# A change to a kernel

A Trainium2 kernel in raw Bass for eight cores. Each change is traced through the code before it is run; then its result is given, and at the end why.

## The inputs

From the reference program:

~~~python
kernel_name = 'mk_adaln_d1_jaxref_r8_c58ec4'
~~~

The reference program's inputs, by name, type and shape, before any split over the cores:

~~~text
L0_attn_x: float32 [8, 512, 128]
L0_attn_wq: float32 [1024, 128]
L0_attn_wk: float32 [1024, 128]
L0_attn_wv: float32 [1024, 128]
L0_attn_wo: float32 [128, 1024]
L0_ffn_g_shared: float32 [128]
L0_ffn_W1_s: float32 [2, 128, 512]
L0_ffn_b1_s: float32 [2, 512]
L0_ffn_W2_s: float32 [2, 512, 128]
L0_ffn_b2_s: float32 [2, 128]
L0_ffn_g_routed: float32 [128]
L0_ffn_W1_r: float32 [8, 128, 512]
L0_ffn_b1_r: float32 [8, 512]
L0_ffn_W2_r: float32 [8, 512, 128]
L0_ffn_b2_r: float32 [8, 128]
L0_ffn_centroids: float32 [128, 8]
L0_c: float32 [8, 128]
L0_wmod: float32 [128, 768]
~~~

## The kernel

This version passes the check below. Parts that the changes do not touch are left out, as marked.

~~~python
from contextlib import ExitStack
import concourse.bass as bass
from concourse import mybir
F32 = mybir.dt.float32
F32R = mybir.dt.float32r
ACT = mybir.ActivationFunctionType
ALU = mybir.AluOpType
AX = mybir.AxisListType
CORES = 8
P = 128
SEQ, C = 512, 128
CHUNKS, DH = 16, 64
PAIRS = CHUNKS // 2
GT = SEQ // CHUNKS
NPOS = GT * CHUNKS
GROUPS = SEQ // GT
QUADS, GQ = SEQ // P, P // GT
IT = NPOS // P
KQ = GQ * IT
TILES = QUADS * KQ
E_S, E_R, HID = 2, 8, 512
E = E_S + E_R
HT = HID // P
TOPK = 2
EPS_LN = 1e-5
EPS_RMS = float(2.0 ** -23)
EULER = 2.718281828459045
RING_S, RING_T, RING_P = 3, 2, 6
RING_H, RING_G, RING_Y, RING_W = 2, 4, 3, 2
EARLY = 7
T_LAG = 5
QK_AT, V_AT, Y_AT = (0, 3, 8, 11), (6, 14), (13, 15, 15, 15)
QK_OUT, QK_LO, V_OUT = 0, 1, 0
PV_AT = (13, 13, 13, 13, 17, 17, 17, 17)
O_AT = 18
TAIL, LAST_TAIL = 32, 77
LAST = 97
HALF_SEQ = SEQ // 2
E_HALVED = E_S + 1
UNITS = ([(e, h, t, HALF_SEQ) for t in (0, HALF_SEQ) for e in range(E_HALVED) for h in range(HT)]
         + [(e, h, 0, SEQ) for e in range(E_HALVED, E) for h in range(HT)])
NU, NA = len(UNITS), E_HALVED * HT
MOD_AT, MOD_STEP, SPLIT_AT, LATE_SPLIT_AT, WARM, KEEP_WARM = 3, 2, 14, 49, 16, 4
FIRST_V_AT = (1, 2)
A_AT = (67, 74, 75) + tuple(range(77, 97))
ROUTE_STEP = 13
W2_LAG, SEL, Y_LAG, END = 4, -3, 5, 9
GATES_AT = NA + 9
SUMS = 1 + E_R
LOW = 32
def end_of(s):
    return NA + (E_S + s) * HT - 1
def sum_of(e):
    return max(0, e - E_S + 1)
def chain(eng, sem):
    seen = [0]
    def link(ins):
        seen[0] += 1
        ins.then_inc(sem, 1)
        eng.wait_ge(sem, seen[0])
    return link
def program(nc, dram):
    with ExitStack() as ctx:
        sem = lambda name: ctx.enter_context(nc.semaphore(name))
        sb = lambda name, shape, dt=F32: ctx.enter_context(nc.sbuf_tensor("t_" + name, shape, dt))
        psum = lambda name: ctx.enter_context(nc.psum_tensor(name, [P, 512], F32))
        ident, lower = sb("ident", [P, P]), sb("lower", [P, E_R, E_R])
        x, hT, hTq = sb("x", [P, QUADS, C]), sb("hT", [P, QUADS, P]), sb("hTq", [P, QUADS, P])
        mod = sb("mod", [P, 4, C])
        modT = sb("modT", [P, 3])
# ... lines 71 to 73 left out
        b1, b2T, cent, g2 = sb("b1", [P, E * HT]), sb("b2T", [P, E]), sb("cent", [P, E_R]), sb("g2", [P, 2])
        b2s = sb("b2s", [P, 1])
# ... lines 76 to 81 left out
        Q, KH, KL = (sb(name, [P, 2, GQ, NPOS], F32R) for name in ("Q", "KH", "KL"))
        V = sb("V", [P, 2, GQ, IT, DH])
        prob = sb("prob", [P, RING_P, NPOS])
        PT = sb("PT", [P, GQ, IT, NPOS])
        O = sb("O", [P, PAIRS, P])
# ... lines 87 to 91 left out
        neg_logit, score = sb("neg_logit", [P, QUADS, E_R]), sb("score", [P, QUADS, E_R])
        total, rank, gate = sb("total", [P, 1]), sb("rank", [P, E_R]), sb("gate", [P, QUADS, E_R])
        higher, same = sb("higher", [P, E_R, E_R]), sb("same", [P, E_R, E_R])
        gT, sel = sb("gT", [P, SEQ], F32R), sb("sel", [P, E_R, P], F32R)
        GH, GL = KH[:, 1], KL[:, 1]
        part, acc = PT[:, 1, 0:3, :], PT[:, 1, 3, :]
        w_late = (Q[:, 0], KH[:, 0], KL[:, 0])
        W_PARTS = ("w1H", "w1L", "w2H", "w2L")
        def weights(name, e):
            return w_early[name][:, e, :] if e < EARLY else w_late[e - EARLY][:, W_PARTS.index(name), :]
        bank_s = [psum("bank_s%d" % i) for i in range(RING_S)]
        bank_t = [psum("bank_t%d" % i) for i in range(RING_T)]
        bank_o, bank_qkv, bank_yu = psum("bank_o"), psum("bank_qkv"), psum("bank_yu")
        VW = IT * DH
        ps_y, ps_u = bank_yu[:, 0:C], bank_yu[:, C:2 * C]
        first_k, first_q = (bank_s[0], bank_s[1], bank_s[2], bank_qkv), (bank_yu, bank_o)
        first_v = (bank_t[1][:, 0:VW], bank_t[1][:, VW:2 * VW], bank_o[:, 0:VW], bank_o[:, VW:2 * VW])
        ps_mod, ps_modT, ps_z = bank_yu, bank_t[1][:, 0:2], bank_t[0]
        bank_h, bank_y = (bank_s[0], bank_s[1]), (bank_t[0], bank_t[1], bank_o)
        bank_g, bank_x, bank_back = (bank_qkv, bank_s[2]), bank_yu, (bank_yu, bank_s[0])
        c_loaded, small_loaded = sem("c_loaded"), sem("small_loaded")
        wmod_loaded = [sem("wmod_loaded%d" % i) for i in range(2)]
        x_loaded = [sem("x_loaded%d" % q) for q in range(QUADS)]
# ... lines 115 to 117 left out
        const_ready, exp_c, silu_ready, modT_done, modT_ready, mod_done, mod_out, wo_ready = map(sem, (
            "const_ready", "exp_c", "silu_ready", "modT_done", "modT_ready", "mod_done", "mod_out", "wo_ready"))
# ... lines 120 to 129 left out
            "unT_done", "un_hi", "un_lo", "logit_done", "logit_out", "score_exp", "cent_ready"))
        w_split, h_done, g_ready, g_hi, g_lo, w2_done, y_gated, acc_done = map(sem, (
            "w_split", "h_done", "g_ready", "g_hi", "g_lo", "w2_done", "y_gated", "acc_done"))
        gate_ready, gT_done, gT_zero, gT_hi, gT_lo, sel_ready, gate_done, gate_out, back_done, res_ready, stored = map(sem, (
            "gate_ready", "gT_done", "gT_zero", "gT_hi", "gT_lo", "sel_ready", "gate_done", "gate_out", "back_done",
            "res_ready", "stored"))
        dve_chain, pool_chain = sem("dve_chain"), sem("pool_chain")
        HALF = (slice(0, DH), slice(DH, P))
        def wait(eng, s, count):
            if count > 0:
                eng.wait_ge(s, count)
        def by_group(rows, bank):
            return bank[rows, :].rearrange("p (c g t) -> p c g t", c=4, g=GQ)
        def into_groups(buf, rows, par, half, odd):
            v = buf[rows, par, :, :].rearrange("p g (c o t) -> p o c g t", o=2, t=GT)
            return v[:, odd, 4 * half:4 * half + 4]
        def o_half(m, p, odd):
            slot = (2 * p + m) % GQ
            return (O[HALF[odd], :, slot * GT:(slot + 1) * GT],
                    bank_o[HALF[m], :].rearrange("p (c o t) -> p o c t", o=2, t=GT)[:, odd])
        def qk_bank(quad, f):
            return first_q[f - 2] if quad == 0 else bank_qkv
        def v_bank(quad, slot):
            return first_v[slot] if quad == 0 else bank_qkv[:, slot % 2 * VW:(slot % 2 + 1) * VW]
        def tail_quad(k, offset):
            if k == LAST_TAIL + offset:
                return QUADS - 1
            q, r = divmod(k - TAIL - offset, KQ)
            return q if r == 0 and 0 <= q < QUADS - 1 else None
        def units_at(k):
            return [A_AT.index(k)] if k in A_AT else []
        def g_buffer(u):
            return prob[:, (TILES + u % RING_G) % RING_P, 0:UNITS[u][3]]
        LATE_UNITS = range(len(A_AT), NU + END)
        def pe_qk(pe, quad, f):
            w, half = (wk, wq)[f // 2], f % 2
            if quad == 0:
                pe.wait_ge(wq_loaded, 16)
            else:
                if quad > 1 or f > 1:
                    pe.wait_ge(v_ready, GQ * quad + f - f % 2)
                if f % 2:
                    pe.wait_ge(part_lo, 2 * (4 * quad + f))
            pe.wait_ge(*((h_ready, quad + 1) if f < 2 else (hq_ready, quad + 1)))
            for c in range(4):
                pair = 4 * half + c
                mm = pe.matmul(qk_bank(quad, f)[:, c * P:(c + 1) * P], w[:, pair * P:(pair + 1) * P], (hT, hTq)[f // 2][:, quad, :],
                               start=True, stop=True)
            mm.then_inc(qk_done, 1)
        def pe_first_k(pe, n):
            half, odd = divmod(n, 2)
            if odd == 0:
                pe.wait_ge(wk_loaded[half], 16)
            pe.wait_ge(h_ready, 1)
            for c in range(4):
# ... lines 185 to 217 left out
        def pe_turn(pe, k):
            kt = k - T_LAG
            if 0 <= kt < TILES:
# ... lines 221 to 224 left out
                pe.wait_ge(p_scaled, kt + 1)
                wait(pe, t_out, kt - RING_T + 1)
                for a in range(IT):
                    mm = pe.transpose(bank_t[kt % RING_T][:, a * P:(a + 1) * P],
                                      prob[:, kt % RING_P, a * P:(a + 1) * P], ident[:])
                mm.then_inc(t_done, 1)
        def pe_values(pe, k):
            quad, kq = divmod(k, KQ)
            if quad + 1 < QUADS and kq in V_AT:
                for slot in range(2):
                    pe_v(pe, quad + 1, 2 * V_AT.index(kq) + slot)
        def pe_products(pe, k):
            for j, at in enumerate(PV_AT):
                p, r = divmod(k - at, 8)
                if r == 0 and 0 <= p < GROUPS // 2:
                    pe_pv(pe, p, j)
        def pe_project(pe, k):
            quad, kq = divmod(k, KQ)
            if quad + 1 < QUADS and kq in QK_AT:
                pe_qk(pe, quad + 1, QK_AT.index(kq))
        def pe_out(pe, k):
            quad, kq = k // KQ - 1, k % KQ
            if not (kq in Y_AT and 0 <= quad < QUADS):
                return
            last = quad == QUADS - 1
            if kq == Y_AT[0]:
                pe.wait_ge(o_dve, 4 * (quad + 1))
                pe.wait_ge(o_act, 4 * (quad + 1))
                wait(pe, logit_out, quad)
                pe.wait_ge(wo_ready, 2)
            for c in range(PAIRS):
                if kq == Y_AT[0 if last else c // 2]:
                    mm = pe.matmul(ps_y, O[:, c, :], wo[:, c * C:(c + 1) * C], start=(c == 0), stop=(c == PAIRS - 1),
                                   skip_group_check=True)
            if kq == Y_AT[0 if last else -1]:
                mm.then_inc(y_done, 1)
        def pe_tail(pe, k):
            quad = tail_quad(k, 6)
            if quad is not None:
                pe.wait_ge(un_ready, quad + 1)
                wait(pe, logit_out, quad)
                pe.transpose(ps_u, unq[:], ident[:]).then_inc(unT_done, 1)
            quad = tail_quad(k, 9)
            if quad is not None:
                if quad == 0:
                    pe.wait_ge(cent_ready, 1)
                pe.wait_ge(un_lo, quad + 1)
                cols = slice(quad * P, (quad + 1) * P)
                for n, (un, ce) in enumerate(((unH, centH), (unL, centH), (unH, centL))):
                    mm = pe.matmul(ps_u[:, 0:E_R], un[:, cols], ce[:], start=(n == 0), stop=(n == 2),
                                   skip_group_check=True)
                mm.then_inc(logit_done, 1)
        def pe_slot(pe, k):
            pe_score(pe, k)
# ... lines 279 to 286 left out
        def pe_pv(pe, p, j):
# ... lines 288 to 299 left out
            if j == 7:
                mm.then_inc(pv_done, 1)
        def pe_unit(pe, u):
            if u < NU:
                e, h, t0, n = UNITS[u]
                if h == 0:
                    pe.wait_ge(w_split, 2 * e + 1)
                if u == 0:
                    pe.wait_ge(exp_done, TILES)
                    pe.wait_ge(un_lo, HALF_SEQ // P)
                if u == NA:
                    pe.wait_ge(un_lo, QUADS)
                wait(pe, g_ready, u - RING_H + 1)
                for n_pass, (w, un) in enumerate((("w1H", unH), ("w1H", unL), ("w1L", unH))):
                    mm = pe.matmul(bank_h[u % RING_H][:, 0:n], weights(w, e)[:, h * P:(h + 1) * P], un[:, t0:t0 + n],
                                   start=(n_pass == 0), stop=(n_pass == 2))
                mm.then_inc(h_done, 1)
                if u == GATES_AT:
                    pe.wait_ge(gate_ready, QUADS)
                    for q in range(QUADS):
                        mm = pe.transpose(bank_x[0:E_R, q * P:(q + 1) * P], gate[:, q, :], ident[:])
                    mm.then_inc(gT_done, 1)
            for s in range(1, SUMS):
                if u == end_of(s) - SEL:
                    if s == 1:
                        pe.wait_ge(gT_lo, 1)
                        pe.wait_ge(sel_ready, 1)
                    wait(pe, gate_out, s - 2)
                    pe.matmul(bank_g[s % 2][:], sel[:, s - 1, :], gT[:], start=True, stop=True).then_inc(gate_done, 1)
            v = u - W2_LAG
            if 0 <= v < NU:
                e, h, t0, n = UNITS[v]
                s = sum_of(e)
                first = h == 0 and (s or e == 0)
                closes = h == HT - 1 and (s or e == E_S - 1)
                if v == 0:
                    pe.wait_ge(t_out, TILES)
                if first and s == 2:
                    pe.wait_ge(o_act, 2 * (GROUPS // 2))
                    pe.wait_ge(o_dve, 2 * (GROUPS // 2))
                if first:
                    wait(pe, y_gated, s - RING_Y + 1)
                if h == 0:
                    pe.wait_ge(w_split, 2 * e + 2)
                pe.wait_ge(g_lo, v + 1)
                for n_pass, (w, g) in enumerate((("w2H", GH), ("w2H", GL), ("w2L", GH))):
                    mm = pe.matmul(bank_y[s % RING_Y][:, t0:t0 + n], weights(w, e)[:, h * P:(h + 1) * P],
                                   g[:, v % RING_G, 0:n], start=bool(first and n_pass == 0),
                                   stop=bool(closes and n_pass == 2), skip_group_check=True)
                mm.then_inc(w2_done, 1)
        def back_at(q):
            return bank_back[q // 2][:, q % 2 * P:(q % 2 + 1) * P]
        def pe_back(pe):
            pe.wait_ge(gT_lo, 1)
            pe.wait_ge(acc_done, E_R - 1)
            pe.wait_ge(g_ready, NU)
            last = part[:, (SUMS - 1) % 3, :]
            for q in range(QUADS):
                pe.matmul(back_at(q), acc[:, q * P:(q + 1) * P], ident[:], start=(q % 2 == 0), stop=False,
                          is_transpose=True, skip_group_check=True)
            pe.wait_ge(y_gated, SUMS)
            for q in range(QUADS):
                mm = pe.matmul(back_at(q), last[:, q * P:(q + 1) * P], ident[:], start=False, stop=True,
                               is_transpose=True, skip_group_check=True)
                if q % 2:
                    mm.then_inc(back_done, 1)
        def act_qk(act, quad, f):
            for odd in range(2):
                act.wait_ge(qk_done, 4 * quad + f - 1)
                act.activation(into_groups((KH, Q)[f // 2], HALF[0], quad % 2, f % 2, odd),
                               by_group(HALF[odd], qk_bank(quad, f)), ACT.Copy).then_inc(part_hi, 1)
        def act_score(act, k):
            if k < TILES:
                act.wait_ge(max_done, k + 1)
                wait(act, t_done, k - RING_P + 1)
                r = k % RING_P
                act.activation(prob[:, r, :], bank_s[k % RING_S][:], ACT.Exp, bias=nmax[:, r:r + 1],
                               accum_out=den[:, r:r + 1]).then_inc(exp_done, 1)
        def act_project(act, k):
            quad, kq = divmod(k - QK_OUT, KQ)
            if 0 <= quad and quad + 1 < QUADS and kq in QK_AT:
                act_qk(act, quad + 1, QK_AT.index(kq))
        def act_turn(act, k):
            kt = k - T_LAG
            if 0 <= kt < TILES:
                g, i = divmod(kt, IT)
                act.wait_ge(t_done, kt + 1)
                if i == 0:
                    wait(act, pv_done, g // 2 - 1)
                act.activation(PT[:, g % GQ, :, i * P:(i + 1) * P],
                               bank_t[kt % RING_T][:].rearrange("p (a q) -> p a q", a=IT), ACT.Copy).then_inc(t_out, 1)
        def act_out(act, k):
            p, r = divmod(k - O_AT, 8)
# ... lines 393 to 398 left out
        def act_first_k(act, n):
            act.wait_ge(first_k_done, n + 1)
            act.activation(into_groups(KH, slice(0, P), 0, *divmod(n, 2)), by_group(slice(0, P), first_k[n]), ACT.Copy
                           ).then_inc(part_hi, 1)
        def act_slot(act, k):
# ... lines 404 to 412 left out
            if quad is not None:
                act.wait_ge(unT_done, quad + 1)
                act.activation(unH[:, quad * P:(quad + 1) * P], ps_u, ACT.Copy).then_inc(un_hi, 1)
            if k == TILES + 1:
                act.preload_act_table_set("gelu_and_others")
            for u in units_at(k):
                act_unit(act, u)
        def act_unit(act, u):
            if u < NU:
# ... lines 422 to 424 left out
                act.wait_ge(h_done, u + 1)
                wait(act, g_lo, u - RING_G + 1)
                b = e * HT + h
                act.activation(g_buffer(u), bank_h[u % RING_H][:, 0:n], ACT.Gelu, bias=b1[:, b:b + 1]
                               ).then_inc(g_ready, 1)
            v = u - 1
            if 0 <= v < NU:
                n = UNITS[v][3]
                if v == 0:
                    act.wait_ge(s_done, TILES)
                wait(act, w2_done, v - RING_G + 1)
                act.wait_ge(g_ready, v + 1)
                act.activation(GH[:, v % RING_G, 0:n], g_buffer(v), ACT.Copy).then_inc(g_hi, 1)
            if u == GATES_AT + 1:
                act.wait_ge(gT_done, 1)
                act.wait_ge(gT_zero, 1)
                act.activation(gT[0:E_R, :], bank_x[0:E_R, :], ACT.Copy).then_inc(gT_hi, 1)
        def dve_qk(dve, quad, f, odd):
            dve.wait_ge(part_hi, 2 * (4 * quad + f) + odd + 1)
            hi, lo = ((KH, KL), (Q, Q))[f // 2]
            dve.tensor_tensor(into_groups(lo, HALF[f // 2], quad % 2, f % 2, odd), by_group(HALF[odd], qk_bank(quad, f)),
                              into_groups(hi, HALF[0], quad % 2, f % 2, odd), ALU.subtract).then_inc(part_lo, 1)
        def dve_first_k(dve, n):
            dve.wait_ge(part_hi, n + 1)
            dve.tensor_tensor(into_groups(KL, slice(0, P), 0, *divmod(n, 2)), by_group(slice(0, P), first_k[n]),
                              into_groups(KH, slice(0, P), 0, *divmod(n, 2)), ALU.subtract).then_inc(part_lo, 1)
        def dve_v(dve, quad, slot):
            dve.wait_ge(v_done, GQ * quad + slot - slot % 2 + 2)
            wait(dve, pv_done, 2 * (quad - 2) + slot // 2 + 1)
            dve.tensor_copy(V[:, quad % 2, slot, :, :], v_bank(quad, slot).rearrange("p (a d) -> p a d", d=DH)
                            ).then_inc(v_ready, 1)
        def dve_slot(dve, link, k):
            p, r = divmod(k - O_AT, 8)
            if r == 0 and 0 <= p < GROUPS // 2:
                dve.wait_ge(pv_done, p + 1)
                wait(dve, y_done, p // 2)
                for odd in range(2):
                    o, sums = o_half(0, p, odd)
# ... lines 463 to 540 left out
        def dve_route(dve, link, quad, step):
# ... lines 542 to 557 left out
            if step == 3:
                link(dve.scalar_tensor_tensor(out=rank[:], in0=rank[:], scalar=TOPK - 0.5, in1=mine, op0=ALU.is_lt,
                                              op1=ALU.mult))
                dve.tensor_scalar(gate[:, quad, :], rank[:], total[:], None, ALU.mult).then_inc(gate_ready, 1)
        def dve_unit(dve, u):
            v = u - 1
            if 0 <= v < NU:
                n = UNITS[v][3]
                dve.wait_ge(g_hi, v + 1)
                dve.tensor_tensor(GL[:, v % RING_G, 0:n], g_buffer(v), GH[:, v % RING_G, 0:n], ALU.subtract
                                  ).then_inc(g_lo, 1)
            if u == GATES_AT + 2:
                dve.wait_ge(gT_hi, 1)
                dve.tensor_tensor(gT[LOW:LOW + E_R, :], bank_x[0:E_R, :], gT[0:E_R, :], ALU.subtract).then_inc(gT_lo, 1)
            for s in range(SUMS):
                if s and u == end_of(s) + Y_LAG - 1:
                    dve.wait_ge(gate_done, s)
                    wait(dve, acc_done, max(s - 3, s // 3))
                    dve.tensor_scalar(part[:, s % 3, :], bank_g[s % 2][:], modT[:, 2:3], None, ALU.mult
                                      ).then_inc(gate_out, 1)
                if u == end_of(s) + Y_LAG:
                    dve.wait_ge(w2_done, end_of(s) + 1)
                    out, y = part[:, s % 3, :], bank_y[s % RING_Y][:]
                    if s == 0:
                        ins = dve.tensor_scalar(out, y, b2s[:], modT[:, 2:3], ALU.add, ALU.mult)
                    else:
                        dve.wait_ge(gate_out, s)
                        ins = dve.scalar_tensor_tensor(out=out, in0=y, scalar=b2T[:, E_S + s - 1:E_S + s], in1=out,
                                                       op0=ALU.add, op1=ALU.mult)
                    ins.then_inc(y_gated, 1)
        def split_step(pool, i):
            e, step = divmod(i, 5)
            w1, w2 = raw[:, e % RING_W, 0, :], raw[:, e % RING_W, 1, :]
            if e == EARLY and step == 0:
                pool.wait_ge(s_done, (QUADS - 1) * KQ)
            if step == 0:
                pool.wait_ge(expert_loaded[e % RING_W], 32 * (e // RING_W + 1))
                k = 0 if e < E_S else 1
                split_link(pool.tensor_scalar(w1, w1, g2[:, k:k + 1], 1.0, ALU.mult, ALU.mult))
            if step == 1:
                split_link(pool.tensor_scalar(weights("w1H", e), w1, 1.0, 0.0, ALU.mult, ALU.add))
            if step == 2:
                pool.tensor_tensor(weights("w1L", e), w1, weights("w1H", e), ALU.subtract).then_inc(w_split, 1)
            if step == 3:
                split_link(pool.tensor_scalar(weights("w2H", e), w2, 1.0, 0.0, ALU.mult, ALU.add))
            if step == 4:
                pool.tensor_tensor(weights("w2L", e), w2, weights("w2H", e), ALU.subtract).then_inc(w_split, 1)
        COPY_BEHIND = (1, 2, 4)
        pool_links = []
        def split_link(ins):
            pool_links[0](ins)
        def pool_slot(pool, k):
            kt = k - 1
            if 0 <= kt < TILES:
                r = kt % RING_P
                pool.wait_ge(rden_done, kt + 1)
                pool.tensor_scalar(prob[:, r, :], prob[:, r, :], rden[:, r:r + 1], 1.0, ALU.mult, ALU.mult
                                   ).then_inc(p_scaled, 1)
            quad = tail_quad(k, 1)
            if quad is not None:
                pool.wait_ge(mv2_ready, quad + 1)
                pool_links[0](pool.tensor_scalar(rstd2[:], mv2[:, 1:2], EPS_LN, 1.0, ALU.add, ALU.mult))
                pool.tensor_tensor(rstd2[:], rstd2[:], minus_half[:], ALU.pow).then_inc(rstd2_ready, 1)
            quad = tail_quad(k, 4)
            if quad is not None:
                pool.wait_ge(ms_ready, quad + 1)
                pool_links[0](pool.tensor_scalar(rr[:], ms[:], C * EPS_RMS, 1.0, ALU.add, ALU.mult))
                pool.tensor_tensor(rr[:], rr[:], minus_half[:], ALU.pow).then_inc(rr_ready, 1)
                pool_links[0](pool.tensor_tensor(gu[:], uq[:], mod[:, 3, :], ALU.mult))
                pool.tensor_tensor(x[:, quad, :], xq[:], gu[:], ALU.add).then_inc(x_out, 1)
            quad = tail_quad(k, 11)
            if quad is not None:
                pool.wait_ge(logit_out, quad + 1)
                pool.tensor_tensor(score[:, quad, :], euler[:], neg_logit[:, quad, :], ALU.pow).then_inc(score_exp, 1)
            if k in SPLIT_SLOTS:
                split_step(pool, SPLIT_SLOTS.index(k))
        SPLIT_SLOTS = list(range(SPLIT_AT, SPLIT_AT + 5 * EARLY)) + list(range(LATE_SPLIT_AT, LATE_SPLIT_AT + 5 * (E - EARLY)))
        def load_expert(eng, e):
            w1, w2, i = ("w1s", "w2s", e) if e < E_S else ("w1r", "w2r", e - E_S)
            done = expert_loaded[e % RING_W]
            eng.dma_start(raw[:, e % RING_W, 0, :], dram[w1][i]).then_inc(done, 16)
            eng.dma_start(raw[:, e % RING_W, 1, :].rearrange("p (h c) -> p h c", h=HT),
                          dram[w2][i].rearrange("(h p) c -> p h c", p=P)).then_inc(done, 16)
        def copy_keys(sp, quad):
            for half in range(2):
                for buf, ready in ((KH, part_hi), (KL, part_lo)):
                    sp.wait_ge(ready, 2 * (4 * quad + half) + 2)
                    cols = slice(8 * half * GT, 8 * (half + 1) * GT)
                    sp.dma_start(buf[HALF[1], quad % 2, :, cols].bitcast(F32),
                                 buf[HALF[0], quad % 2, :, cols].bitcast(F32)).then_inc(k_copied, 16)
        block = ctx.enter_context(nc.Block())
        @block.sync
        def _(sp):
            xr = dram["x"].rearrange("(q p) c -> p q c", p=P)
            sp.dma_start(x[:, 0, :], xr[:, 0, :]).then_inc(x_loaded[0], 16)
            sp.dma_start(wmod[:, 0:2 * C], dram["wmod"][:, 0:2 * C]).then_inc(wmod_loaded[0], 16)
            for i in range(2):
                cols = slice(i * 4 * P, (i + 1) * 4 * P)
                sp.dma_start(wk[:, cols], dram["wkT"][:, cols]).then_inc(wk_loaded[i], 16)
            sp.dma_start(wq[:], dram["wqT"]).then_inc(wq_loaded, 16)
            sp.dma_start(wv[:], dram["wvT"]).then_inc(wv_loaded, 16)
            sp.dma_start(wmod[:, 2 * C:], dram["wmod"][:, 2 * C:]).then_inc(wmod_loaded[1], 16)
            for name, t in (("cent", cent), ("g2", g2), ("b1", b1), ("b2T", b2T)):
                sp.dma_start(t[:], dram[name]).then_inc(small_loaded, 16)
            sp.dma_start(wo[:], dram["woT"]).then_inc(wo_loaded, 16)
            sp.wait_ge(mod_done, 2)
            for e in range(E):
                if e >= RING_W:
                    sp.wait_ge(w_split, 2 * (e - RING_W + 1))
                load_expert(sp, e)
                if e in COPY_BEHIND:
                    copy_keys(sp, COPY_BEHIND.index(e) + 1)
            out = dram["out"].rearrange("(q p) c -> p q c", p=P)
            for i in range(2):
                half = slice(i * QUADS // 2, (i + 1) * QUADS // 2)
                sp.wait_ge(res_ready, i + 1)
                sp.dma_start(out[:, half, :], x[:, half, :]).then_inc(stored, 16)
            sp.wait_ge(stored, 32)
        @block.tensor
        def _(pe):
            pe.wait_ge(const_ready, 1)
            for i in range(WARM):
                pe.transpose(bank_s[0][:, 0:P], ident[:], ident[:])
            pe.wait_ge(silu_ready, 1)
            pe.wait_ge(wmod_loaded[0], 16)
            for k in range(2):
                mm = pe.matmul(ps_modT[:, k:k + 1], wmod[:, k * C:(k + 1) * C], sc[:], start=True, stop=True)
            mm.then_inc(modT_done, 1)
            pe.wait_ge(z_ready, 1)
            pe.transpose(ps_z[:, 0:P], hT[:, 0, :], ident[:]).then_inc(zT_done, 1)
            for i in range(KEEP_WARM):
                pe.transpose(bank_s[0][:, 0:P], ident[:], ident[:])
            for n in range(4):
                pe_first_k(pe, n)
            for f in range(2, 4):
                pe_qk(pe, 0, f)
            pe.wait_ge(z_ready, QUADS)
            for q in range(1, QUADS):
                mm = pe.transpose(ps_z[:, q * P:(q + 1) * P], hT[:, q, :], ident[:])
            mm.then_inc(zT_done, 1)
            for k in range(LAST):
                pe_slot(pe, k)
                if k in FIRST_V_AT:
                    for slot in range(2):
                        pe_v(pe, 0, 2 * FIRST_V_AT.index(k) + slot)
                if k == MOD_AT:
                    pe.wait_ge(wmod_loaded[1], 16)
                    pe.wait_ge(silu_ready, 2)
                    pe.matmul(ps_mod[:], scB[:], wmod[:, 2 * C:6 * C], start=True, stop=True).then_inc(mod_done, 1)
                if k == MOD_AT + MOD_STEP:
                    pe.wait_ge(mod_out, 1)
                    pe.matmul(ps_mod[:, 0:1], wmod[:, 5 * C:6 * C], sc[:], start=True, stop=True).then_inc(mod_done, 1)
            for u in LATE_UNITS:
                pe_unit(pe, u)
            pe_back(pe)
        @block.scalar
        def _(act):
            act.preload_act_table_set("exp_and_others")
            act.dma_start(cT[:], dram["cT"]).then_inc(c_loaded, 16)
            xr = dram["x"].rearrange("(q p) c -> p q c", p=P)
            for q in range(1, QUADS):
                act.dma_start(x[:, q, :], xr[:, q, :]).then_inc(x_loaded[q], 16)
            act.wait_ge(c_loaded, 16)
            act.activation(ec[:], cT[:], ACT.Exp, scale=-1.0).then_inc(exp_c, 1)
            act.wait_ge(modT_ready, 1)
            for q in range(QUADS):
                act.wait_ge(zT_done, min(q, 1) + 1)
                act.activation(hT[:, q, :], ps_z[:, q * P:(q + 1) * P], ACT.Identity, scale=modT[:, 1:2],
                               bias=modT[:, 0:1]).then_inc(h_ready, 1)
                if q == 0:
                    for n in range(4):
                        act_first_k(act, n)
                    for f in range(2, 4):
                        act_qk(act, 0, f)
            for k in range(LAST):
                act_slot(act, k)
                if k == MOD_AT:
                    act.wait_ge(mod_done, 1)
                    act.activation(mod[:].rearrange("p k c -> p (k c)"), ps_mod[:], ACT.Copy).then_inc(mod_out, 1)
                if k == MOD_AT + MOD_STEP:
                    act.wait_ge(mod_done, 2)
                    act.activation(modT[:, 2:3], ps_mod[:, 0:1], ACT.Copy).then_inc(mod_out, 1)
            for u in LATE_UNITS:
                act_unit(act, u)
        @block.vector
        def _(dve):
            link = chain(dve, dve_chain)
            def statistics(q):
                dve.wait_ge(x_loaded[q], 16)
                wait(dve, mv_ready, q)
                link(dve.bn_stats(stats[:], x[:, q, :]))
                dve.bn_aggr(mv[:, q, :], stats[:]).then_inc(mv_ready, 1)
# ... lines 750 to 764 left out
            dve.wait_ge(silu_ready, 1)
            dve.tensor_copy(scB[:], sc[:].to_broadcast([P, P])).then_inc(silu_ready, 1)
            statistics(2)
            dve_first_k(dve, 0)
# ... lines 769 to 777 left out
            for k in range(LAST):
# ... lines 779 to 784 left out
                if k == MOD_AT + 12:
                    dve.wait_ge(small_loaded, 64)
                    link(dve.tensor_copy(centH[:], cent[:]))
                    dve.tensor_tensor(centL[:], cent[:], centH[:], ALU.subtract).then_inc(cent_ready, 1)
                    dve.tensor_tensor(b2s[:], b2T[:, 0:1], b2T[:, 1:2], ALU.add)
                    dve.wait_ge(const_ready, 1)
                    dve.tensor_scalar(gT[:].rearrange("p (q c) -> p q c", q=QUADS),
                                      ident[:].unsqueeze(1).to_broadcast([P, QUADS, P]), 0.0, None, ALU.mult
                                      ).then_inc(gT_zero, 1)
                    dve.tensor_tensor(sel[:], ident[:, 0:E_R].unsqueeze(2).to_broadcast([P, E_R, P]),
                                      ident[:, LOW:LOW + E_R].unsqueeze(2).to_broadcast([P, E_R, P]), ALU.add
                                      ).then_inc(sel_ready, 1)
            for u in LATE_UNITS:
                dve_unit(dve, u)
            for i in range(2):
                half = slice(i * QUADS // 2, (i + 1) * QUADS // 2)
                dve.wait_ge(back_done, i + 1)
                dve.tensor_tensor(x[:, half, :], bank_back[i][:, 0:HALF_SEQ].rearrange(
                    "p (q c) -> p q c", c=C), x[:, half, :], ALU.add).then_inc(res_ready, 1)
        @block.gpsimd
        def _(pool):
            link = chain(pool, pool_chain)
            pool_links.append(link)
            link(pool.memset(ident[:], 0.0))
            pool.affine_select(out=ident[:], in_=ident[:], compare_op=ALU.not_equal, fill=1.0, base=0,
                               pattern=[[-1, P]], channel_multiplier=1).then_inc(const_ready, 1)
            link(pool.memset(minus_half[:], -0.5))
            def scaled(q):
                pool.wait_ge(h_ready, q + 1)
                pool.tensor_scalar(hTq[:, q, :], hT[:, q, :], float(DH) ** -0.5, 1.0, ALU.mult, ALU.mult
                                   ).then_inc(hq_ready, 1)
            for q in range(QUADS):
                if q == 1:
                    scaled(0)
                pool.wait_ge(mv_ready, q + 1)
                link(pool.tensor_scalar(rstd[:, q:q + 1], mv[:, q, 1:2], EPS_LN, 1.0, ALU.add, ALU.mult))
                pool.tensor_tensor(rstd[:, q:q + 1], rstd[:, q:q + 1], minus_half[:], ALU.pow).then_inc(rstd_ready, 1)
            for q in range(1, QUADS):
                scaled(q)
            link(pool.memset(lower[:], 1.0))
            pool.affine_select(out=lower[:], in_=lower[:], compare_op=ALU.is_gt, fill=0.0, base=0,
                               pattern=[[1, E_R], [-1, E_R]], channel_multiplier=0)
            pool.memset(euler[:], EULER)
            for k in range(LAST):
                pool_slot(pool, k)
            for s in range(1, SUMS - 1):
                pool.wait_ge(y_gated, s + 1)
                wait(pool, acc_done, s - 1)
                first = part[:, 0, :] if s == 1 else acc
                pool.tensor_tensor(acc, first, part[:, s % 3, :], ALU.add).then_inc(acc_done, 1)
def kernel(L0_attn_x, L0_attn_wq, L0_attn_wk, L0_attn_wv, L0_attn_wo, L0_ffn_g_shared, L0_ffn_W1_s, L0_ffn_b1_s,
           L0_ffn_W2_s, L0_ffn_b2_s, L0_ffn_g_routed, L0_ffn_W1_r, L0_ffn_b1_r, L0_ffn_W2_r, L0_ffn_b2_r,
           L0_ffn_centroids, L0_c, L0_wmod):
    import numpy as np
    import concourse.bacc as bacc
    from concourse.bass_utils import run_bass_kernel_spmd
    a = lambda v: np.asarray(v)
    shared = {
        "wqT": a(L0_attn_wq).T, "wkT": a(L0_attn_wk).T, "wvT": a(L0_attn_wv).T,
        "woT": a(L0_attn_wo).T.reshape(PAIRS, P, C).transpose(1, 0, 2).reshape(P, PAIRS * C),
        "wmod": a(L0_wmod),
        "g2": np.stack([a(L0_ffn_g_shared), a(L0_ffn_g_routed)], axis=1),
        "w1s": a(L0_ffn_W1_s), "w2s": a(L0_ffn_W2_s), "w1r": a(L0_ffn_W1_r), "w2r": a(L0_ffn_W2_r),
        "b1": np.concatenate([a(L0_ffn_b1_s), a(L0_ffn_b1_r)]).reshape(E * HT, P).T,
        "b2T": np.concatenate([a(L0_ffn_b2_s), a(L0_ffn_b2_r)]).T, "cent": a(L0_ffn_centroids),
    }
    shared = {k + "_dram": np.ascontiguousarray(v) for k, v in shared.items()}
    rows, cond = a(L0_attn_x), a(L0_c)
    maps = [dict(shared, x_dram=np.ascontiguousarray(rows[b]), cT_dram=np.ascontiguousarray(cond[b:b + 1].T))
            for b in range(CORES)]
    nc = bacc.Bacc("TRN2", target_bir_lowering=False, num_devices=1)
    dram = {k[:-5]: nc.dram_tensor(k, v.shape, F32, kind="ExternalInput").ap() for k, v in maps[0].items()}
    dram["out"] = nc.dram_tensor("out_dram", (SEQ, C), F32, kind="ExternalOutput").ap()
    program(nc, dram)
    r = run_bass_kernel_spmd(nc, maps, core_ids=list(range(CORES)))
    return np.stack([r.results[b]["out_dram"] for b in range(CORES)])
~~~

## The check

Each version is built for the chip and then run in the instruction-level simulator with its race detector on. The run must end, and the outputs must be finite and agree with the reference within bounds. A version can fail by a data race, a semaphore race, a deadlock, NaN or inf, wrong values, a read of memory that it has not written, or a refusal by the build. The simulator fills memory that was never written with NaN and refuses most reads of bytes that still belong to an earlier tile.

## Change 1, to the kernel above

~~~diff
--- before.py
+++ after.py
@@ -26,7 +26,7 @@
 EPS_RMS = float(2.0 ** -23)
 EULER = 2.718281828459045
 RING_S, RING_T, RING_P = 3, 2, 6
-RING_H, RING_G, RING_Y, RING_W = 2, 4, 3, 2
+RING_H, RING_G, RING_Y, RING_W = 2, 4, 5, 2
 EARLY = 7
 T_LAG = 5
 QK_AT, V_AT, Y_AT = (0, 3, 8, 11), (6, 14), (13, 15, 15, 15)
@@ -34,22 +34,30 @@
 PV_AT = (13, 13, 13, 13, 17, 17, 17, 17)
 O_AT = 18
 TAIL, LAST_TAIL = 32, 77
+LAST_Y = 77
 LAST = 97
 HALF_SEQ = SEQ // 2
-E_HALVED = E_S + 1
-UNITS = ([(e, h, t, HALF_SEQ) for t in (0, HALF_SEQ) for e in range(E_HALVED) for h in range(HT)]
-         + [(e, h, 0, SEQ) for e in range(E_HALVED, E) for h in range(HT)])
+E_HALVED = 6
+HALF_TWO = (0, HALF_SEQ)
+UNITS = ([(e, h, t, HALF_SEQ) for t in HALF_TWO for e in range(E_HALVED) for h in range(HT)]
+         + [(e, h, 0, SEQ) for e in range(E_HALVED, E - 1) for h in range(HT)]
+         + [(E - 1, h, t, HALF_SEQ) for t in HALF_TWO for h in range(HT)])
 NU, NA = len(UNITS), E_HALVED * HT
-MOD_AT, MOD_STEP, SPLIT_AT, LATE_SPLIT_AT, WARM, KEEP_WARM = 3, 2, 14, 49, 16, 4
+MOD_AT, MOD_STEP, WARM, KEEP_WARM = 3, 2, 16, 4
+SPLIT_PLAN = ((9, 33), (34, 36), (37, 43), (45, 48), (49, 54), (68, 73), (82, 87))
+SPLIT_SLOTS = [k for first, last in SPLIT_PLAN for k in range(first, last)]
+COPY_BEHIND = (1, 2, 5)
 FIRST_V_AT = (1, 2)
-A_AT = (67, 74, 75) + tuple(range(77, 97))
+A_AT = (67, 68, 69, 70, 71, 72, 73, 74, 74, 75, 75, 76, 76) + tuple(range(77, 97))
 ROUTE_STEP = 13
-W2_LAG, SEL, Y_LAG, END = 4, -3, 5, 9
-GATES_AT = NA + 9
+W2_LAG, END = 4, 9
+GATES_AT = 34
 SUMS = 1 + E_R
-LOW = 32
-def end_of(s):
-    return NA + (E_S + s) * HT - 1
+SUM_AT = (36, 42, 44, 47, 49, 57, 61, 65, 69, 73)
+BACK_AT = 71
+def end_of(n):
+    e = min(n + 1, E - 1)
+    return max(u for u in range(NU) if UNITS[u][0] == e and (n != SUMS - 1 or UNITS[u][2] == 0))
 def sum_of(e):
     return max(0, e - E_S + 1)
 def chain(eng, sem):
@@ -92,9 +100,12 @@
         neg_logit, score = sb("neg_logit", [P, QUADS, E_R]), sb("score", [P, QUADS, E_R])
         total, rank, gate = sb("total", [P, 1]), sb("rank", [P, E_R]), sb("gate", [P, QUADS, E_R])
         higher, same = sb("higher", [P, E_R, E_R]), sb("same", [P, E_R, E_R])
-        gT, sel = sb("gT", [P, SEQ], F32R), sb("sel", [P, E_R, P], F32R)
+        gT = sb("gT", [P, SEQ])
+        gates = nc.dram_tensor("gates", (E_R, SEQ), F32, kind="Internal").ap()
         GH, GL = KH[:, 1], KL[:, 1]
-        part, acc = PT[:, 1, 0:3, :], PT[:, 1, 3, :]
+        acc = PT[:, 3, 3, :]
+        def part(n):
+            return PT[:, n // IT, n % IT, :]
         w_late = (Q[:, 0], KH[:, 0], KL[:, 0])
         W_PARTS = ("w1H", "w1L", "w2H", "w2L")
         def weights(name, e):
@@ -107,8 +118,8 @@
         first_k, first_q = (bank_s[0], bank_s[1], bank_s[2], bank_qkv), (bank_yu, bank_o)
         first_v = (bank_t[1][:, 0:VW], bank_t[1][:, VW:2 * VW], bank_o[:, 0:VW], bank_o[:, VW:2 * VW])
         ps_mod, ps_modT, ps_z = bank_yu, bank_t[1][:, 0:2], bank_t[0]
-        bank_h, bank_y = (bank_s[0], bank_s[1]), (bank_t[0], bank_t[1], bank_o)
-        bank_g, bank_x, bank_back = (bank_qkv, bank_s[2]), bank_yu, (bank_yu, bank_s[0])
+        bank_h, bank_y = (bank_s[0], bank_s[1]), (bank_t[0], bank_t[1], bank_o, bank_s[2], bank_qkv)
+        bank_x, bank_back = bank_yu, (bank_yu, bank_t[0])
         c_loaded, small_loaded = sem("c_loaded"), sem("small_loaded")
         wmod_loaded = [sem("wmod_loaded%d" % i) for i in range(2)]
         x_loaded = [sem("x_loaded%d" % q) for q in range(QUADS)]
@@ -130,9 +141,9 @@
             "unT_done", "un_hi", "un_lo", "logit_done", "logit_out", "score_exp", "cent_ready"))
         w_split, h_done, g_ready, g_hi, g_lo, w2_done, y_gated, acc_done = map(sem, (
             "w_split", "h_done", "g_ready", "g_hi", "g_lo", "w2_done", "y_gated", "acc_done"))
-        gate_ready, gT_done, gT_zero, gT_hi, gT_lo, sel_ready, gate_done, gate_out, back_done, res_ready, stored = map(sem, (
-            "gate_ready", "gT_done", "gT_zero", "gT_hi", "gT_lo", "sel_ready", "gate_done", "gate_out", "back_done",
-            "res_ready", "stored"))
+        gate_ready, gT_done, gT_out, gate_out, back_done, res_ready, stored = map(sem, (
+            "gate_ready", "gT_done", "gT_out", "gate_out", "back_done", "res_ready", "stored"))
+        gates_stored, gate_loaded = sem("gates_stored"), [sem("gate_loaded%d" % i) for i in range(2)]
         dve_chain, pool_chain = sem("dve_chain"), sem("pool_chain")
         HALF = (slice(0, DH), slice(DH, P))
         def wait(eng, s, count):
@@ -157,7 +168,7 @@
             q, r = divmod(k - TAIL - offset, KQ)
             return q if r == 0 and 0 <= q < QUADS - 1 else None
         def units_at(k):
-            return [A_AT.index(k)] if k in A_AT else []
+            return [u for u, at in enumerate(A_AT) if at == k]
         def g_buffer(u):
             return prob[:, (TILES + u % RING_G) % RING_P, 0:UNITS[u][3]]
         LATE_UNITS = range(len(A_AT), NU + END)
@@ -244,19 +255,21 @@
                 pe_qk(pe, quad + 1, QK_AT.index(kq))
         def pe_out(pe, k):
             quad, kq = k // KQ - 1, k % KQ
-            if not (kq in Y_AT and 0 <= quad < QUADS):
+            last = k == LAST_Y
+            if last:
+                quad = QUADS - 1
+            elif not (kq in Y_AT and 0 <= quad < QUADS - 1):
                 return
-            last = quad == QUADS - 1
-            if kq == Y_AT[0]:
+            if last or kq == Y_AT[0]:
                 pe.wait_ge(o_dve, 4 * (quad + 1))
                 pe.wait_ge(o_act, 4 * (quad + 1))
                 wait(pe, logit_out, quad)
                 pe.wait_ge(wo_ready, 2)
             for c in range(PAIRS):
-                if kq == Y_AT[0 if last else c // 2]:
+                if last or kq == Y_AT[c // 2]:
                     mm = pe.matmul(ps_y, O[:, c, :], wo[:, c * C:(c + 1) * C], start=(c == 0), stop=(c == PAIRS - 1),
                                    skip_group_check=True)
-            if kq == Y_AT[0 if last else -1]:
+            if last or kq == Y_AT[-1]:
                 mm.then_inc(y_done, 1)
         def pe_tail(pe, k):
             quad = tail_quad(k, 6)
@@ -319,13 +332,6 @@
                     for q in range(QUADS):
                         mm = pe.transpose(bank_x[0:E_R, q * P:(q + 1) * P], gate[:, q, :], ident[:])
                     mm.then_inc(gT_done, 1)
-            for s in range(1, SUMS):
-                if u == end_of(s) - SEL:
-                    if s == 1:
-                        pe.wait_ge(gT_lo, 1)
-                        pe.wait_ge(sel_ready, 1)
-                    wait(pe, gate_out, s - 2)
-                    pe.matmul(bank_g[s % 2][:], sel[:, s - 1, :], gT[:], start=True, stop=True).then_inc(gate_done, 1)
             v = u - W2_LAG
             if 0 <= v < NU:
                 e, h, t0, n = UNITS[v]
@@ -334,10 +340,10 @@
                 closes = h == HT - 1 and (s or e == E_S - 1)
                 if v == 0:
                     pe.wait_ge(t_out, TILES)
-                if first and s == 2:
+                if first and s == 2 and t0 == 0:
                     pe.wait_ge(o_act, 2 * (GROUPS // 2))
                     pe.wait_ge(o_dve, 2 * (GROUPS // 2))
-                if first:
+                if first and t0 == 0:
                     wait(pe, y_gated, s - RING_Y + 1)
                 if h == 0:
                     pe.wait_ge(w_split, 2 * e + 2)
@@ -349,20 +355,18 @@
                 mm.then_inc(w2_done, 1)
         def back_at(q):
             return bank_back[q // 2][:, q % 2 * P:(q % 2 + 1) * P]
-        def pe_back(pe):
-            pe.wait_ge(gT_lo, 1)
-            pe.wait_ge(acc_done, E_R - 1)
-            pe.wait_ge(g_ready, NU)
-            last = part[:, (SUMS - 1) % 3, :]
-            for q in range(QUADS):
-                pe.matmul(back_at(q), acc[:, q * P:(q + 1) * P], ident[:], start=(q % 2 == 0), stop=False,
-                          is_transpose=True, skip_group_check=True)
-            pe.wait_ge(y_gated, SUMS)
-            for q in range(QUADS):
-                mm = pe.matmul(back_at(q), last[:, q * P:(q + 1) * P], ident[:], start=False, stop=True,
-                               is_transpose=True, skip_group_check=True)
-                if q % 2:
-                    mm.then_inc(back_done, 1)
+        def pe_back(pe, half):
+            if half == 0:
+                pe.wait_ge(gT_out, 1)
+                pe.wait_ge(acc_done, E_R - 2)
+                pe.wait_ge(y_gated, SUMS - 1)
+            for n, rows in enumerate((acc, part(SUMS - 2), part(SUMS - 1))):
+                if n == 2:
+                    pe.wait_ge(y_gated, SUMS + half)
+                for q in range(2 * half, 2 * half + 2):
+                    mm = pe.matmul(back_at(q), rows[:, q * P:(q + 1) * P], ident[:], start=(n == 0 and q % 2 == 0),
+                                   stop=(n == 2), is_transpose=True, skip_group_check=True)
+            mm.then_inc(back_done, 1)
         def act_qk(act, quad, f):
             for odd in range(2):
                 act.wait_ge(qk_done, 4 * quad + f - 1)
@@ -437,8 +441,7 @@
                 act.activation(GH[:, v % RING_G, 0:n], g_buffer(v), ACT.Copy).then_inc(g_hi, 1)
             if u == GATES_AT + 1:
                 act.wait_ge(gT_done, 1)
-                act.wait_ge(gT_zero, 1)
-                act.activation(gT[0:E_R, :], bank_x[0:E_R, :], ACT.Copy).then_inc(gT_hi, 1)
+                act.activation(gT[0:E_R, :], bank_x[0:E_R, :], ACT.Copy).then_inc(gT_out, 1)
         def dve_qk(dve, quad, f, odd):
             dve.wait_ge(part_hi, 2 * (4 * quad + f) + odd + 1)
             hi, lo = ((KH, KL), (Q, Q))[f // 2]
@@ -566,25 +569,25 @@
                 dve.wait_ge(g_hi, v + 1)
                 dve.tensor_tensor(GL[:, v % RING_G, 0:n], g_buffer(v), GH[:, v % RING_G, 0:n], ALU.subtract
                                   ).then_inc(g_lo, 1)
-            if u == GATES_AT + 2:
-                dve.wait_ge(gT_hi, 1)
-                dve.tensor_tensor(gT[LOW:LOW + E_R, :], bank_x[0:E_R, :], gT[0:E_R, :], ALU.subtract).then_inc(gT_lo, 1)
-            for s in range(SUMS):
-                if s and u == end_of(s) + Y_LAG - 1:
-                    dve.wait_ge(gate_done, s)
-                    wait(dve, acc_done, max(s - 3, s // 3))
-                    dve.tensor_scalar(part[:, s % 3, :], bank_g[s % 2][:], modT[:, 2:3], None, ALU.mult
-                                      ).then_inc(gate_out, 1)
-                if u == end_of(s) + Y_LAG:
-                    dve.wait_ge(w2_done, end_of(s) + 1)
-                    out, y = part[:, s % 3, :], bank_y[s % RING_Y][:]
-                    if s == 0:
-                        ins = dve.tensor_scalar(out, y, b2s[:], modT[:, 2:3], ALU.add, ALU.mult)
-                    else:
-                        dve.wait_ge(gate_out, s)
-                        ins = dve.scalar_tensor_tensor(out=out, in0=y, scalar=b2T[:, E_S + s - 1:E_S + s], in1=out,
-                                                       op0=ALU.add, op1=ALU.mult)
-                    ins.then_inc(y_gated, 1)
+            if u in SUM_AT:
+                n = SUM_AT.index(u)
+                s, cols = min(n, SUMS - 1), slice(0, SEQ)
+                if n >= SUMS - 1:
+                    cols = slice((n - SUMS + 1) * HALF_SEQ, (n - SUMS + 2) * HALF_SEQ)
+                dve.wait_ge(w2_done, end_of(n) + 1)
+                out, y = part(s)[:, cols], bank_y[s % RING_Y][:, cols]
+                if s == 0:
+                    ins = dve.tensor_scalar(out, y, b2s[:], modT[:, 2:3], ALU.add, ALU.mult)
+                else:
+                    dve.wait_ge(gate_out, s)
+                    ins = dve.scalar_tensor_tensor(out=out, in0=y, scalar=b2T[:, E_S + s - 1:E_S + s], in1=out,
+                                                   op0=ALU.add, op1=ALU.mult)
+                ins.then_inc(y_gated, 1)
+        def dve_back(dve, half):
+            quads = slice(2 * half, 2 * half + 2)
+            dve.wait_ge(back_done, half + 1)
+            dve.tensor_tensor(x[:, quads, :], bank_back[half][:, 0:HALF_SEQ].rearrange("p (q c) -> p q c", c=C),
+                              x[:, quads, :], ALU.add).then_inc(res_ready, 1)
         def split_step(pool, i):
             e, step = divmod(i, 5)
             w1, w2 = raw[:, e % RING_W, 0, :], raw[:, e % RING_W, 1, :]
@@ -602,7 +605,6 @@
                 split_link(pool.tensor_scalar(weights("w2H", e), w2, 1.0, 0.0, ALU.mult, ALU.add))
             if step == 4:
                 pool.tensor_tensor(weights("w2L", e), w2, weights("w2H", e), ALU.subtract).then_inc(w_split, 1)
-        COPY_BEHIND = (1, 2, 4)
         pool_links = []
         def split_link(ins):
             pool_links[0](ins)
@@ -631,7 +633,6 @@
                 pool.tensor_tensor(score[:, quad, :], euler[:], neg_logit[:, quad, :], ALU.pow).then_inc(score_exp, 1)
             if k in SPLIT_SLOTS:
                 split_step(pool, SPLIT_SLOTS.index(k))
-        SPLIT_SLOTS = list(range(SPLIT_AT, SPLIT_AT + 5 * EARLY)) + list(range(LATE_SPLIT_AT, LATE_SPLIT_AT + 5 * (E - EARLY)))
         def load_expert(eng, e):
             w1, w2, i = ("w1s", "w2s", e) if e < E_S else ("w1r", "w2r", e - E_S)
             done = expert_loaded[e % RING_W]
@@ -667,6 +668,11 @@
                 load_expert(sp, e)
                 if e in COPY_BEHIND:
                     copy_keys(sp, COPY_BEHIND.index(e) + 1)
+            sp.wait_ge(gT_out, 1)
+            sp.dma_start(gates, gT[0:E_R, :]).then_inc(gates_stored, 16)
+            sp.wait_ge(gates_stored, 16)
+            for s in range(1, SUMS):
+                sp.dma_start(part(s), gates[s - 1, :].partition_broadcast(P)).then_inc(gate_loaded[(s - 1) // 4], 16)
             out = dram["out"].rearrange("(q p) c -> p q c", p=P)
             for i in range(2):
                 half = slice(i * QUADS // 2, (i + 1) * QUADS // 2)
@@ -708,8 +714,10 @@
                     pe.wait_ge(mod_out, 1)
                     pe.matmul(ps_mod[:, 0:1], wmod[:, 5 * C:6 * C], sc[:], start=True, stop=True).then_inc(mod_done, 1)
             for u in LATE_UNITS:
+                if u == BACK_AT:
+                    pe_back(pe, 0)
                 pe_unit(pe, u)
-            pe_back(pe)
+            pe_back(pe, 1)
         @block.scalar
         def _(act):
             act.preload_act_table_set("exp_and_others")
@@ -787,20 +795,11 @@
                     link(dve.tensor_copy(centH[:], cent[:]))
                     dve.tensor_tensor(centL[:], cent[:], centH[:], ALU.subtract).then_inc(cent_ready, 1)
                     dve.tensor_tensor(b2s[:], b2T[:, 0:1], b2T[:, 1:2], ALU.add)
-                    dve.wait_ge(const_ready, 1)
-                    dve.tensor_scalar(gT[:].rearrange("p (q c) -> p q c", q=QUADS),
-                                      ident[:].unsqueeze(1).to_broadcast([P, QUADS, P]), 0.0, None, ALU.mult
-                                      ).then_inc(gT_zero, 1)
-                    dve.tensor_tensor(sel[:], ident[:, 0:E_R].unsqueeze(2).to_broadcast([P, E_R, P]),
-                                      ident[:, LOW:LOW + E_R].unsqueeze(2).to_broadcast([P, E_R, P]), ALU.add
-                                      ).then_inc(sel_ready, 1)
             for u in LATE_UNITS:
+                if u == BACK_AT:
+                    dve_back(dve, 0)
                 dve_unit(dve, u)
-            for i in range(2):
-                half = slice(i * QUADS // 2, (i + 1) * QUADS // 2)
-                dve.wait_ge(back_done, i + 1)
-                dve.tensor_tensor(x[:, half, :], bank_back[i][:, 0:HALF_SEQ].rearrange(
-                    "p (q c) -> p q c", c=C), x[:, half, :], ALU.add).then_inc(res_ready, 1)
+            dve_back(dve, 1)
         @block.gpsimd
         def _(pool):
             link = chain(pool, pool_chain)
@@ -827,11 +826,14 @@
             pool.memset(euler[:], EULER)
             for k in range(LAST):
                 pool_slot(pool, k)
-            for s in range(1, SUMS - 1):
+            for s in range(1, SUMS):
+                if s % 4 == 1:
+                    pool.wait_ge(gate_loaded[s // 4], 64)
+                pool.tensor_scalar(part(s), part(s), modT[:, 2:3], 1.0, ALU.mult, ALU.mult).then_inc(gate_out, 1)
+            for s in range(1, SUMS - 2):
                 pool.wait_ge(y_gated, s + 1)
                 wait(pool, acc_done, s - 1)
-                first = part[:, 0, :] if s == 1 else acc
-                pool.tensor_tensor(acc, first, part[:, s % 3, :], ALU.add).then_inc(acc_done, 1)
+                pool.tensor_tensor(acc, part(0) if s == 1 else acc, part(s), ALU.add).then_inc(acc_done, 1)
 def kernel(L0_attn_x, L0_attn_wq, L0_attn_wk, L0_attn_wv, L0_attn_wo, L0_ffn_g_shared, L0_ffn_W1_s, L0_ffn_b1_s,
            L0_ffn_W2_s, L0_ffn_b2_s, L0_ffn_g_routed, L0_ffn_W1_r, L0_ffn_b1_r, L0_ffn_W2_r, L0_ffn_b2_r,
            L0_ffn_centroids, L0_c, L0_wmod):
~~~

### Trace

1. The diff, in order.
- Constants: `RING_Y` 3 to 5, `E_HALVED` 6, last expert also halved, new `A_AT`, `SPLIT_PLAN`, `COPY_BEHIND` (1, 2, 5), `SUM_AT`, `BACK_AT` 71, new `end_of`.
- Buffers: `sel` is removed, `gT` becomes F32, DRAM `gates` is new, `part(n)` takes PT rows 0 to 8, `acc` is PT[3,3].
- Banks: `bank_y` gains bank_s[2] and bank_qkv; `bank_g` goes; `bank_back` is (bank_yu, bank_t[0]).
- Semaphores: `gT_out`, `gates_stored`, `gate_loaded[2]` are new; `gate_done`, `sel_ready`, `gT_zero`, `gT_hi`, `gT_lo` go.
- PE: `LAST_Y` in `pe_out`; gate broadcast matmuls removed; ring waits only for `t0 == 0`; `pe_back` by halves.
- DVE: sums by `SUM_AT`; `dve_back` by halves.
- SP and Pool: gates go through DRAM; Pool scales them and forms six partial sums.

2. Units. Experts 0-5 in two halves give units 0-47, experts 6-8 give 48-59, and expert 9 gives 60-63 (columns 0:256) and 64-67 (256:512). NU = 68, NA = 24. `A_AT` has 13 + 20 = 33 entries, so `LATE_UNITS` is 33..76, which includes `GATES_AT` 34, all `SUM_AT` values and 71. Unit 24 falls at k = 88, after the last tail slot of PE, 77 + 9 = 86, so its `un_lo` wait has a source ahead. `LAST_Y` 77 equals the old 64 + 13.

3. Splits. Plan lengths are 24, 2, 6, 3, 5, 5, 5 = 50 = 5 × 10. Expert 7 starts at index 35, slot 49, and waits `s_done` 48; its target Q[:,0] last served quad 2, tiles 32-47. Load 5 waits `w_split` 8, split index 19, slot 28; the quad 3 key copy then needs K parts projected at slots 32 and 35, before scores at 48. Load 6 follows, and its split starts at index 30, slot 41. No cycle here. Split step 0 reads `g2` from slot 9 instead of 14; whatever prepares it may lie in the left-out DVE lines, so this stays unjudged.

4. Are the early `g_buffer` writes over live probabilities? Buffers are 4, 5, 0, 1, tiles 58-61. ACT waits `h_done`, issued by PE at slot 67 or later, after the turn of at least tile 61 at slot 66. The Trainium skill's page "TensorE: Matmul & The Clock Gate" says matmuls complete in program order, so those reads are over.

5. Gate path. PE transposes at u = 34 after `gate_ready` 4; ACT copies to gT[0:8] and increments `gT_out`; SP waits it, stores, waits `gates_stored` 16, and loads rows s = 1..8. Each of the two semaphores collects exactly 4 × 16 = 64, and Pool waits 64 at s = 1 and s = 5, so no partial count suffices. PT's old PV readers precede `gT_done` on PE. Pool reads SBUF only. DVE waits `gate_out` s before `in1=out`. Closed.

6. Sums. `end_of(n)` is 31, 35, 39, 43, 47, 51, 55, 59, 63, 67. First trip: u = 36 waits `w2_done` 32, made by PE at u = 35. Middle: n = 5, u = 57 waits 52, PE u = 55. Last: n = 9, u = 73 waits 68, PE u = 71. Pool makes `acc_done` 6 from parts 0-6; PE adds parts 7 and 8. Nothing is counted twice.

7. Does the looser ring wait lose data? s = 5 reuses bank_t[0] after `y_gated` 1; s = 8 reuses bank_y[3], bank_s[2], after `y_gated` 4, n = 3. A second half skips the wait, and its start matmul clears written-bits of the whole bank. The PSUM page says bits, not data, are cleared, and the first-half group is finished, so the values survive.

8. Does a reader share the bank with a second half? For s = 0..4, DVE waits for the second half's last unit, so PE has already moved to another bank. For s = 8 `end_of(8)` is 63, only the first half. DVE at u = 69 does `dve.wait_ge(w2_done, end_of(n) + 1)`, 64, then `wait_ge(gate_out, 8)`, then reads `bank_y[3][:, 0:256]` on all 128 partitions. PE after v = 63 goes on to u = 68, 69, 70 and writes `bank_y[3][:, 256:512]` for v = 64, 65, 66.

9. Is anything holding PE back? For v = 64 the ring wait is skipped since `t0 == 256`. `w_split` 20 was met. `g_lo` 65 comes from DVE at u = 65, and `g_lo` 68 at u = 68, all before the DVE read. None of these needs n = 8. The `pe_back(pe, 0)` call waits `y_gated` 9, which does order v = 67, but it stands before `pe_unit(71)`, behind v = 64-66. In the other direction DVE waits 64, not 67.

10. Same bytes? No: columns are disjoint. Same bank and quadrants: yes, bank_s[2], all four. The skill's PSUM page states that a TensorE write against a VectorE read in one bank and quadrant collides even at disjoint columns, raises `PSUM_COLLISION` and can give wrong data, and that guarding must go by bank. Timing favours overlap: `w2_done` 64 lets DVE on only through ACT's copy and DVE's subtract for v = 67, while PE can go on to v = 64, whose `g_lo` is already present.

11. Remaining: back banks. Half 0 uses bank_yu after `gT_out`; half 1 uses bank_t[0], whose last reader n = 5 is within `y_gated` 8. DVE reads each after its own `back_done`. Within a bank only q even starts, in the first of three passes; the other two accumulate. DVE at u = 71 waits `back_done` 1; PE needs `y_gated` 9 from DVE u = 69, so no deadlock.

12. Weighing: queues drain, counts agree, values would be right if the bank could be shared. The one fault traced is PE units 64-66 writing bank_s[2] while DVE's n = 8 sum reads it, with no semaphore between. The forecast is an unordered PSUM bank conflict; the remaining doubt is whether the detector judges disjoint columns of one bank by bytes.

Verdict before the run: it fails with a data race (chance of passing: 36 in 100).

### Result

The version failed with a data race.

~~~text
PsumBankConflict: PSUM bank conflict (core 0): DVE READ(bank_s2) and the earlier PE WRITE(bank_s2) both use PSUM bank 2, partitions 0-31, and nothing orders them: the earlier instruction is PE instruction #1146 and engine DVE is only synchronized with PE instructions through #1140.
Prior Instruction I-1773 :  PE Matmult out=[dt.float32@bank_s2_set+256:[[512, 128], [1, 256]]] in=[dt.float32r@t_KH_set+2560:[[4096, 128], [1, 256]], dt.float32r@t_KL_set+1664:[[4096, 128], [1, 128]]] start_tensor_calc=False stop_tensor_calc=False tile_size=(128, 128) tile_position=(0, 0)  update:S[w2_done]++1
Current Instruction I-3441 : DVE TensorScalarPtr wait:S[gate_out]>=8 out=[dt.float32@t_PT_set+4096:[[8192, 128], [1, 256]]] in=[dt.float32@bank_s2_set:[[512, 128], [1, 256]], dt.float32@t_b2T_set+9:[[10, 128], [1, 1]], dt.float32@t_PT_set+4096:[[8192, 128], [1, 256]]] op0=AluOpType.add reverse0=False op1=AluOpType.mult reverse1=False apply_transpose=False is_tensor_scalar_addr=False is_scalar_tensor_tensor=True is_tensor_tensor_scan=False negate_second_output=False  update:S[y_gated]++1
~~~

## Trying a fix

Steps 8 to 10 found this fault: PE units 64 to 66 write `bank_s2` columns 256:512 (Prior, offset +256) while the n = 8 DVE sum reads columns 0:256 (Current). DVE is ordered only through PE #1140, the write is #1146. The second half needs a free bank: bank_qkv, once `y_gated` is 5.

~~~diff
--- before.py
+++ after.py
@@ -173,4 +173,6 @@
             return prob[:, (TILES + u % RING_G) % RING_P, 0:UNITS[u][3]]
         LATE_UNITS = range(len(A_AT), NU + END)
+        def y_slot(s, t0):
+            return s + int(s == SUMS - 1 and t0 > 0)
         def pe_qk(pe, quad, f):
             w, half = (wk, wq)[f // 2], f % 2
@@ -344,11 +346,11 @@
                     pe.wait_ge(o_act, 2 * (GROUPS // 2))
                     pe.wait_ge(o_dve, 2 * (GROUPS // 2))
-                if first and t0 == 0:
-                    wait(pe, y_gated, s - RING_Y + 1)
+                if first and (t0 == 0 or s == SUMS - 1):
+                    wait(pe, y_gated, y_slot(s, t0) - RING_Y + 1)
                 if h == 0:
                     pe.wait_ge(w_split, 2 * e + 2)
                 pe.wait_ge(g_lo, v + 1)
                 for n_pass, (w, g) in enumerate((("w2H", GH), ("w2H", GL), ("w2L", GH))):
-                    mm = pe.matmul(bank_y[s % RING_Y][:, t0:t0 + n], weights(w, e)[:, h * P:(h + 1) * P],
+                    mm = pe.matmul(bank_y[y_slot(s, t0) % RING_Y][:, t0:t0 + n], weights(w, e)[:, h * P:(h + 1) * P],
                                    g[:, v % RING_G, 0:n], start=bool(first and n_pass == 0),
                                    stop=bool(closes and n_pass == 2), skip_group_check=True)
@@ -576,5 +578,5 @@
                     cols = slice((n - SUMS + 1) * HALF_SEQ, (n - SUMS + 2) * HALF_SEQ)
                 dve.wait_ge(w2_done, end_of(n) + 1)
-                out, y = part(s)[:, cols], bank_y[s % RING_Y][:, cols]
+                out, y = part(s)[:, cols], bank_y[y_slot(s, cols.start) % RING_Y][:, cols]
                 if s == 0:
                     ins = dve.tensor_scalar(out, y, b2s[:], modT[:, 2:3], ALU.add, ALU.mult)
~~~

Slot 9 % 5 = 4 puts the last half in bank_qkv, whose earlier user is s = 4; `y_gated` 5 covers that read, made by DVE at u = 49, long before PE's u = 68, so no cycle arises. The n = 8 read keeps bank_s[2] to itself, and n = 9 reads bank_qkv after `w2_done` 68. No space is added. What remains is a fault in the final back passes that the first one hid. Chance of passing: 88 in 100.

The patched version passed the check.

The run confirms the repair: the check passed, though the patched version was not run on a chip. The patch cures the fault. It gives up no printed part of the change. Expert 9 is still drained by halves and the first half's sum may still overlap the second half's matmuls, now in different banks. The one added wait, `y_gated` 5, is met by bank_qkv's earlier reader, sum 4. DVE makes that sum at u = 49, before the `g_lo` 65 of u = 65 for which v = 64 already waits, so the wait states the bank's order but demands nothing new of DVE. The try's sentence that a fault remains in the final back passes was wrong as a statement: the patched version passed with those passes unchanged.

## Why change 1 failed

The deciding rule, in the message and on the Trainium skill's PSUM page, is that PE and DVE may not touch one bank and quadrant unordered, even at disjoint columns. The page says such a pair raises `PSUM_COLLISION` and can return wrong data, so an overlap harms a chip too (not run). Before the change, DVE read each sum only after its last unit in `w2_done`, and the bank's next user waited for `y_gated`.

The trace in hindsight. The forecast was right. Steps 8 to 10 decided it, and they hold. The result settles step 12's doubt: between two engines in PSUM, as here PE and DVE, the detector judges by bank and quadrant, not bytes. Step 10's "Timing favours overlap" is an estimate the report does not need. Step 3 left the preparation of `g2` open because it may lie in left-out lines; the patched version keeps the split plan, so the check accepts it. No second fault was named, and none showed once the first was mended.

To carry over. When one accumulated output is split into column halves that are drained separately, check that the PE writes of the second half are ordered with the first half's drain, or go to another bank whose previous reader is ordered before them.
